# A change to a kernel

A Trainium2 kernel in raw Bass for eight cores. Each change is traced through the code before it is run; then its result is given, and at the end why.

## The inputs

From the reference program:

~~~python
kernel_name = 'mk_adaln_d1_jaxref_r4_1b4b87'
~~~

The reference program's inputs, by name, type and shape, before any split over the cores:

~~~text
L0_attn_x: float32 [8, 512, 512]
L0_attn_Wk: float32 [512, 512]
L0_attn_Wv: float32 [512, 512]
L0_attn_Wr: float32 [512, 512]
L0_attn_Wo: float32 [512, 512]
L0_attn_time_decay: float32 [16, 32]
L0_attn_time_first: float32 [16, 32]
L0_ffn_w_gate_up: float32 [4096, 512]
L0_ffn_w_proj: float32 [512, 2048]
L0_c: float32 [8, 512]
L0_wmod: float32 [512, 3072]
~~~

## The kernel

This version passes the check below. Parts that the changes do not touch are left out, as marked.

~~~python
import math
from contextlib import ExitStack
import concourse.bass as bass
from concourse import mybir
F32 = mybir.dt.float32
F32R = mybir.dt.float32r
BF16 = mybir.dt.bfloat16
ALU = mybir.AluOpType
ACT = mybir.ActivationFunctionType
CORES = 8
P = 128
T = 512
D = 512
HID = 2048
KD = D // P
TT = T // P
HALF = T // 2
GROUP = 64
NJ = HID // P
BLOCK = 1024
PIECE = 512
N_MOD = 6 * KD
RING_MOD = 4
RING_RAW = 3
RING_GU = 6
RING_Q = 5
RING_SCALE = 3
RING_HID = 3
LN_EPS = 1e-5
DEN_EPS = 1e-6
W_MIN, W_MAX = math.exp(-10.0), math.exp(10.0)
RMS_EPS = 2.0 ** -23
SCALE_MIN = 1.0011717677116394e-08
SA = tuple(2 * k for k in range(KD))
CA = tuple(2 * k + 1 for k in range(KD))
GA, SB, CB, GB = (tuple(range(2 * KD + n * KD, 3 * KD + n * KD)) for n in range(4))
SHARED_MODS = SB + CB[:2] + GB
VECTOR_CB = CB[2:]
LATE_COLUMNS = (2, 3)
BLOCKS = [("gu", 0), ("gu", 1)]
for i in range(NJ // 2 - 1):
    BLOCKS += [("gu", 2 * i + 2), ("proj", i), ("gu", 2 * i + 3)]
BLOCKS += [("proj", NJ // 2 - 1)]
POSITION = {blk: q for q, blk in enumerate(BLOCKS)}
N_BLOCKS = len(BLOCKS)
ATTN_BLOCKS = 5
PIECES = 3
LATE_BLOCKS = range(3, ATTN_BLOCKS)
POOL_SIGNS = [0, 2, 3, 4] + [q for q in range(ATTN_BLOCKS, N_BLOCKS) if BLOCKS[q][0] == "proj"]
VECTOR_SIGNS = [q for q in range(N_BLOCKS) if q not in POOL_SIGNS]
STEPS_BEFORE = 2 * (ATTN_BLOCKS + 1) + 1
GB_BESIDE = {10: GB[:2], 12: GB[2:]}
POOL_OUT = (1, 2)
VECTOR_OUT = (0, 3)
KVR_PARTS = [(c, ws) for c in (0, 1) for ws in (slice(0, 1), slice(1, 3))] + [(c, slice(0, 3)) for c in range(2, KD)]
FIRST_PRODUCTS = []
for k in range(KD):
    FIRST_PRODUCTS += [(0, 0, k, (0, 1, 2)), (0, 1, k, (0,))]
    if k > 0:
        FIRST_PRODUCTS += [(1, 0, k - 1, (0, 1, 2))]
FIRST_PRODUCTS += [(1, 0, KD - 1, (0, 1, 2))] + [(0, 1, k, (w,)) for w in (1, 2) for k in range(KD)]
T1_BANKS = (0, 1, 2, 7)
KVR_BANKS = ((3, 4, 5), (0, 1, 2))
Y_BANKS = (3, 4, 5, 6)
BCAST_BANK = 6
MEAN_BANK = 7
T2_BANKS = ((0, 1), (2, 3))
UP_BANKS = (4, 5, 6)
HOLD_BANKS = (6, 2)
WARM_UP, WARM_UP_AGAIN, HOLD_ROWS, HOLD_HALF = 90, 12, 48, 18
def attn_ffn_block(nc, x, c_row, wmod_t, w_kvr, w_o, blocks, decay_in, first_in, out):
    x_v = x.rearrange("(t p) d -> t p d", p=P)
    out_v = out.rearrange("(t p) d -> t p d", p=P)
    wmod_v = wmod_t.rearrange("(i n) p d -> i p n d", n=2)
    with ExitStack() as ctx:
        def sem(name):
            return ctx.enter_context(nc.semaphore(name))
        def keep(name, shape, dt, stack=ctx):
            return stack.enter_context(nc.sbuf_tensor(name, shape, dt))
        bank = [ctx.enter_context(nc.psum_tensor(f"bank{n}", [P, PIECE], F32)) for n in range(8)]
        with ExitStack() as early:
            kvr_hi = keep("kvr_hi", [P, KD, 3, KD, P], F32R, early)
            kvr_raw = keep("kvr_raw", [P, KD, 3, KD, P], F32, early)
        with ExitStack() as early:
            keep("kvr_hi_again", [P, KD, 3, KD, P], F32, early)
            kvr_lo = keep("kvr_lo", [P, KD, 3, KD, P], F32R, early)
        wq_proj = keep("wq_proj", [P, NJ // 2, 2, PIECE], F32R)
        h2 = keep("h2", [P, 2, KD, T], F32R)
        wo_hi = keep("wo_hi", [P, KD, D], F32R)
# ... lines 90 to 117 left out
        raw = keep("raw", [P, RING_RAW, BLOCK], F32)
        q_abs = keep("q_abs", [P, RING_Q, BLOCK], BF16)
        q_sign = keep("q_sign", [P, RING_Q, BLOCK], BF16)
        q_scale = keep("q_scale", [P, RING_SCALE, BLOCK], BF16)
        q_mask = keep("q_mask", [P, BLOCK], BF16)
# ... lines 123 to 174 left out
        h2f_ready = sem("h2f_ready")
        h2f_late_ready = sem("h2f_late_ready")
        h2_hi_ready = sem("h2_hi_ready")
        h2_lo_ready = sem("h2_lo_ready")
        kvr_hi_ready = sem("kvr_hi_ready")
        rv_hi_ready = sem("rv_hi_ready")
        kvr_lo_ready = sem("kvr_lo_ready")
        kvr_filled = sem("kvr_filled")
        exp_ready = sem("exp_ready")
        er_ready = sem("er_ready")
        clip_done = sem("clip_done")
        first_done = sem("first_done")
        den_done = sem("den_done")
        er1_ready = sem("er1_ready")
        wv_ready = sem("wv_ready")
        num_done = sem("num_done")
        prod_done = sem("prod_done")
        rec_done = sem("rec_done")
        rwf_ready = sem("rwf_ready")
        rw_hi_ready = sem("rw_hi_ready")
        rw_lo_ready = sem("rw_lo_ready")
        last_hid_lo_ready = sem("last_hid_lo_ready")
        last_ssq_ready = sem("last_ssq_ready")
        last_ready = sem("last_ready")
        last_lo_ready = sem("last_lo_ready")
        wo_scaled = sem("wo_scaled")
        wo_hi_ready = sem("wo_hi_ready")
        wo_lo_ready = sem("wo_lo_ready")
        y_filled = sem("y_filled")
        x2_ready = sem("x2_ready")
        abs_ready = sem("abs_ready")
        sign_ready = sem("sign_ready")
        mean_filled = sem("mean_filled")
        mean_read = sem("mean_read")
        scale_ready = sem("scale_ready")
        rest_ready = sem("rest_ready")
        mask_ready = sem("mask_ready")
        value_ready = sem("value_ready")
        masked = sem("masked")
        pool_wq_ready = sem("pool_wq_ready")
        vector_wq_ready = sem("vector_wq_ready")
        up_filled = sem("up_filled")
        silu_ready = sem("silu_ready")
        hid_ready = sem("hid_ready")
        hi_ready = sem("hi_ready")
        lo_ready = sem("lo_ready")
        sq_ready = sem("sq_ready")
        ssq_ready = sem("ssq_ready")
        down_done = sem("down_done")
        ssq_filled = sem("ssq_filled")
        ms_ready = sem("ms_ready")
        inv_ready = sem("inv_ready")
        out_filled = sem("out_filled")
        out_scaled = sem("out_scaled")
        out_rooted = sem("out_rooted")
        vector_out_ready = sem("vector_out_ready")
        pool_out_ready = sem("pool_out_ready")
        def gu_place(j):
            return (j + 2) % RING_GU
        def wait_wq(engine, q):
            if q in POOL_SIGNS:
                engine.wait_ge(pool_wq_ready, POOL_SIGNS.index(q) + 1)
            else:
                engine.wait_ge(vector_wq_ready, VECTOR_SIGNS.index(q) + 1)
        def wait_kvr_hi(engine, n):
            if n == 1:
                engine.wait_ge(rv_hi_ready, 1)
            else:
                engine.wait_ge(kvr_hi_ready, n + 1 if n == 0 else n)
        def quantized_place(engine, q):
            kind, n = BLOCKS[q]
            if kind == "gu":
                if n >= RING_GU:
                    engine.wait_ge(up_filled, 2 * (n - RING_GU) + 2)
                return wq_gu[:, gu_place(n)].rearrange("p k g n -> p (k g n)")
            engine.wait_ge(kvr_filled, 3 * KD)
            return wq_proj[:, n].rearrange("p a n -> p (a n)")
        def beside(j, first, count):
            return range(min(first + PIECES * max(j - 1, 0), count), min(first + PIECES * j, count))
        def pieces_beside(j):
            return beside(j, 2 * ATTN_BLOCKS, 2 * N_BLOCKS)
        def late_column(k):
            return stage[:, k - LATE_COLUMNS[0], 0:HALF]
        def columns_2_bank(n, k):
            return bank[T2_BANKS[n][k // 2]][:, (k % 2) * HALF:(k % 2 + 1) * HALF]
        def half_of(rows, k, n):
            return rows[:, k, n * HALF:(n + 1) * HALF]
        block = ctx.enter_context(nc.Block())
        @block.sync
        def _(sp):
            def load_wmod(i):
                if i >= RING_MOD:
                    last = 2 * (i - RING_MOD) + 1
                    if last in SHARED_MODS:
                        sp.wait_ge(mod_sums, SHARED_MODS.index(last) + 1)
                    else:
                        sp.wait_ge(mod_done, last + 1)
                sp.dma_start(wmod_sb[:, i % RING_MOD], wmod_v[i]).then_inc(wmod_in[i % RING_MOD], 16)
            def load_kvr(n):
                c, ws = KVR_PARTS[n]
                sp.dma_start(kvr_raw[:, c, ws], w_kvr[c][:, ws]).then_inc(kvr_in[n], 16)
            def load_raw(q):
                if q >= RING_RAW:
                    sp.wait_ge(sign_ready, q - RING_RAW + 1)
                sp.dma_start(raw[:, q % RING_RAW], blocks[q]).then_inc(raw_in[q % RING_RAW], 16)
            for t in range(TT):
# ... lines 281 to 303 left out
            load_wmod(9)
            for q in range(3, N_BLOCKS):
                load_raw(q)
                if q == ATTN_BLOCKS + 2:
                    load_wmod(10)
                    load_wmod(11)
# ... lines 310 to 316 left out
        def _(pe):
            def mean_of_groups(q, piece):
                pe.wait_ge(abs_ready, q + 1)
                if 2 * q + piece > 0:
                    pe.wait_ge(mean_read, 2 * q + piece)
                nc.tensor.matmul(bank[MEAN_BANK][:], group_mean[:], q_abs[:, q % RING_Q, piece * PIECE:(piece + 1) * PIECE],
                                 start=True, stop=True).then_inc(mean_filled, 1)
            def broadcast_gate(n, into):
                pe.wait_ge(diag_ready, (n + 1) * KD)
                for k in range(KD):
                    mm = nc.tensor.matmul(bank[into][:, k * P:(k + 1) * P], ones[:], diag[:, k, :],
                                          start=True, stop=True)
                mm.then_inc(bcast_filled, 1)
            def kvr_part(c, w):
                return [n for n, (cn, ws) in enumerate(KVR_PARTS) if cn == c and ws.start <= w < ws.stop][0]
            def first_kvr_tiles():
                for hp, wp, k, ws in FIRST_PRODUCTS:
                    for w in ws:
                        if (wp, w) == (0, 0):
                            if hp == 0:
                                pe.wait_ge(h_hi_ready, k + 1)
                            elif k < 2:
                                pe.wait_ge(h_lo_ready, k + 1)
                            else:
                                pe.wait_ge(h_lo_late_ready, k - 1)
                        if hp == 0 and k == 0 and w < 2:
                            if wp:
                                pe.wait_ge(kvr_lo_ready, kvr_part(0, w) + 1)
                            else:
                                wait_kvr_hi(pe, kvr_part(0, w))
                        last_one = (hp, wp, k) == ((1, 0, KD - 1) if w == 0 else (0, 1, KD - 1))
                        mm = nc.tensor.matmul(bank[KVR_BANKS[0][w]][:], (kvr_hi, kvr_lo)[wp][:, 0, w, k, :], h[:, hp, k, :],
                                              start=(hp, wp, k) == (0, 0, 0), stop=last_one)
                        if last_one:
                            mm.then_inc(kvr_filled, 1)
            def kvr_tile(c, w):
                into = bank[KVR_BANKS[c % 2][w]]
                products = ((0, 0), (1, 0), (0, 1)) if c == 1 else ((0, 0), (0, 1), (1, 0))
                for hp, wp in products:
                    if hp == 0 and w == KVR_PARTS[kvr_part(c, w)][1].start:
                        if wp:
                            pe.wait_ge(kvr_lo_ready, kvr_part(c, w) + 1)
                        else:
                            wait_kvr_hi(pe, kvr_part(c, w))
                    for k in range(KD):
                        if c == 1 and (hp, wp, k) == (0, 0, 0):
                            pe.wait_ge(hf_late_ready if w == 2 else hf_ready, 1 if w == 2 else w + 1)
                        first_one, last_one = (hp, wp, k) == (0, 0, 0), (hp, wp) == products[-1] and k == KD - 1
                        mm = nc.tensor.matmul(into[:], (kvr_hi, kvr_lo)[wp][:, c, w, k, :], h[:, hp, k, :],
                                              start=first_one, stop=last_one)
                mm.then_inc(kvr_filled, 1)
            def project(t, c):
                for rp, op in ((0, 0), (1, 0), (0, 1)):
                    mm = nc.tensor.matmul(bank[Y_BANKS[t]][:], rw[:, rp, c, t * P:(t + 1) * P], (wo_hi, wo_lo)[op][:, c, :],
                                          start=(c == 0 and rp == 0 and op == 0), stop=(c == KD - 1 and op == 1))
                if c == KD - 1:
                    mm.then_inc(y_filled, 1)
            def rows_2(n):
                for t in (0, 1):
                    pe.wait_ge(xn_ready, TT + 2 * n + t + 1)
                    for k in range(KD):
                        into = bank[T2_BANKS[n][k // 2]]
                        col = (k % 2) * HALF + t * P
                        mm = nc.tensor.transpose(into[:, col:col + P], xn2[:, 2 * n + t, k * P:(k + 1) * P], ident[:])
                        if t == 1:
                            mm.then_inc(t2_filled, 1)
            def up_tile(n, amid=()):
                j, g = divmod(n, 2)
                wait_wq(pe, POSITION["gu", j])
                if n >= 3:
                    pe.wait_ge(hid_ready if (n - 3) % 2 else silu_ready, (n - 3) // 2 + 1)
                for part in range(2):
                    for k in range(KD):
# ... lines 390 to 395 left out
            def first_tiles(half, part):
                tokens = slice(half * HALF, (half + 1) * HALF)
                for k in range(KD):
                    pe.wait_ge((h2_hi_ready, h2_lo_ready)[part], half * KD + k + 1)
                    if half == 0 and part == 0 and k == 0:
                        wait_wq(pe, POSITION["gu", 0])
                    for g in range(2):
                        mm = nc.tensor.matmul(bank[UP_BANKS[g]][:, tokens], wq_gu[:, gu_place(0), k, g, :],
                                              h2[:, part, k, tokens], start=(part == 0 and k == 0),
                                              stop=(part == 1 and k == KD - 1))
                        if half == 1 and part == 1 and k == KD - 1:
                            mm.then_inc(up_filled, 1)
            def down_tile(j, t):
                for part in range(2):
                    mm = nc.tensor.matmul(bank[t][:], hid_s[:, j % RING_HID, part, t * P:(t + 1) * P],
                                          wq_proj[:, j // 2, j % 2, :],
                                          start=(j == 0 and part == 0), stop=(j == NJ - 1 and part == 1))
                return mm
            def wait_down(j):
                wait_wq(pe, POSITION["proj", j // 2])
                pe.wait_ge(lo_ready, j + 1)
            def hold_clock(count, into):
                for _ in range(count):
                    nc.tensor.matmul(bank[into][:, 0:P], group_mean[:], group_mean[:], start=True, stop=True)
# ... lines 420 to 445 left out
            for c in range(KD):
# ... lines 447 to 449 left out
                if c < KD - 1:
                    pe.wait_ge(rw_lo_ready, c + 1)
                else:
                    pe.wait_ge(last_lo_ready, 1)
                for t in range(TT):
# ... lines 455 to 470 left out
            for j in range(NJ):
                pieces = [divmod(p, 2) for p in pieces_beside(j)]
                sooner = 1 if j < 2 else 0
                if j > 0:
                    up_tile(2 * j, pieces[:sooner])
# ... lines 476 to 481 left out
                if j >= 2:
# ... lines 483 to 488 left out
                    mm.then_inc(down_done, 1)
                else:
                    for q, piece in pieces[2:3]:
                        mean_of_groups(q, piece)
            pe.wait_ge(mean_read, 2 * N_BLOCKS)
            broadcast_gate(1, MEAN_BANK)
            wait_down(NJ - 2)
# ... lines 496 to 507 left out
        def _(act):
            def magnitude(q):
                act.wait_ge(raw_in[q % RING_RAW], (q // RING_RAW + 1) * 16)
                if q >= RING_Q:
                    wait_wq(act, q - RING_Q)
                nc.scalar.activation(q_abs[:, q % RING_Q, :], raw[:, q % RING_RAW], ACT.Abs).then_inc(abs_ready, 1)
            def sign_of(q):
                nc.scalar.activation(q_sign[:, q % RING_Q, :], raw[:, q % RING_RAW], ACT.Sign).then_inc(sign_ready, 1)
            def abs_and_sign(q):
                magnitude(q)
                sign_of(q)
            def take_mean(q, piece):
                act.wait_ge(mean_filled, 2 * q + piece + 1)
                if q >= RING_SCALE and piece == 0:
                    act.wait_ge(value_ready, q - RING_SCALE + 1)
                nc.scalar.activation(q_scale[:, q % RING_SCALE, piece * PIECE:(piece + 1) * PIECE], bank[MEAN_BANK][:],
                                     ACT.Copy).then_inc(mean_read, 1)
            def split_hi(n):
                c, ws = KVR_PARTS[n]
                act.wait_ge(kvr_in[n], 16)
                nc.scalar.activation(kvr_hi[:, c, ws], kvr_raw[:, c, ws], ACT.Copy).then_inc(kvr_hi_ready, 1)
            def take_gate(n, rows, into):
                act.wait_ge(bcast_filled, n + 1)
                nc.scalar.activation(rows[:], bank[into][:], ACT.Copy).then_inc(bcast_read, 1)
# ... lines 532 to 534 left out
            def columns_hi(k):
                act.wait_ge(t1_filled, k + 1)
                act.wait_ge(mod_done, 2 * k + 2)
                nc.scalar.activation(h[:, 0, k, :], bank[T1_BANKS[k]][:], ACT.Identity, scale=mod[:, CA[k]:CA[k] + 1],
                                     bias=mod[:, SA[k]:SA[k] + 1]).then_inc(h_hi_ready, 1)
            def columns(k):
                nc.scalar.activation(stage[:, k % 2, :], bank[T1_BANKS[k]][:], ACT.Identity, scale=mod[:, CA[k]:CA[k] + 1],
                                     bias=mod[:, SA[k]:SA[k] + 1]).then_inc(hf_ready, 1)
# ... lines 543 to 556 left out
            def exp_k(c):
                act.wait_ge(kvr_filled, 3 * c + 1)
                if c >= 2:
                    act.wait_ge(wv_ready, c - 1)
                nc.scalar.activation(kw[:, c % 2, :], bank[KVR_BANKS[c % 2][0]][:], ACT.Exp).then_inc(exp_ready, 1)
            def exp_r(c):
                act.wait_ge(kvr_filled, 3 * c + 2)
                if c >= 2:
                    act.wait_ge(prod_done, c - 1)
                e = er[:, c % 2, :]
                nc.scalar.activation(e, bank[KVR_BANKS[c % 2][1]][:], ACT.Exp, scale=-1.0).then_inc(er_ready, 1)
                act.wait_ge(er_ready, c + 1)
                nc.scalar.activation(e, e, ACT.Copy, bias=1.0).then_inc(er1_ready, 1)
            def split_rw_hi(c):
                if c < KD - 1:
                    act.wait_ge(rwf_ready, c + 1)
                else:
                    act.wait_ge(last_ready, 1)
                nc.scalar.activation(rw[:, 0, c, :], stage[:, c % 2, :], ACT.Copy).then_inc(rw_hi_ready, 1)
            def split_wo_hi(k):
                act.wait_ge(wo_scaled, k + 1)
                nc.scalar.activation(wo_hi[:, k, :], wo_raw[:, k, :], ACT.Copy).then_inc(wo_hi_ready, 1)
            def sum_products(n):
                act.wait_ge(mod_products, SHARED_MODS.index(n) + 1)
                w = wmod_sb[:, n // 2 % RING_MOD, n % 2, :]
                nc.scalar.activation(w, w, ACT.Copy, accum_out=mod[:, n:n + 1]).then_inc(mod_sums, 1)
            def diagonals(n, cols):
                act.wait_ge(gate_step, 4 * n + 4)
                if n > 0:
                    act.wait_ge(bcast_filled, n)
                for k in range(KD):
                    nc.scalar.activation(diag[:, k, :], ident[:], ACT.Copy,
                                         scale=mod[:, cols[k]:cols[k] + 1]).then_inc(diag_ready, 1)
# ... lines 590 to 629 left out
            sum_products(CB[1])
            act.wait_ge(mod_sums, SHARED_MODS.index(CB[1]) + 1)
            nc.scalar.activation(mod[:, CB[0]:CB[1] + 1], mod[:, CB[0]:CB[1] + 1], ACT.Copy, bias=1.0).then_inc(cb_ready, 1)
            sign_of(5)
            def columns_2(n, k, out, done):
                act.wait_ge(t2_filled, n * KD + 2 * (k // 2) + 2)
                if k < 2:
                    act.wait_ge(cb_ready, 1)
                else:
                    act.wait_ge(mod_done, GA[-1] + 1 + len(VECTOR_CB))
                nc.scalar.activation(out, columns_2_bank(n, k), ACT.Identity, scale=mod[:, CB[k]:CB[k] + 1],
                                     bias=mod[:, SB[k]:SB[k] + 1]).then_inc(done, 1)
            for n in range(2):
                for k in range(KD):
                    if n > 0 and k == LATE_COLUMNS[0]:
                        act.wait_ge(h2f_late_ready, len(LATE_COLUMNS))
                    columns_2(n, k, half_of(h2[:, 0], k, n), h2_hi_ready)
                    if n > 0 and k not in LATE_COLUMNS:
                        act.wait_ge(h2_lo_ready, k + 1)
                        columns_2(n, k, h2f[:, k, :], h2f_ready)
# ... lines 650 to 654 left out
            def split_hid(j):
                act.wait_ge(hid_ready, j + 1)
                if j >= RING_HID:
                    act.wait_ge(down_done, j - RING_HID + 1)
                nc.scalar.activation(hid_s[:, j % RING_HID, 0, :], hid[:, j % 2, :], ACT.Copy).then_inc(hi_ready, 1)
            def square(j):
                if j >= 3:
                    act.wait_ge(ssq_ready, j - 2)
                nc.scalar.activation(ssq[:] if j == 0 else hid_sq[:, j % 2, :], hid[:, j % 2, :],
                                     ACT.Square).then_inc(sq_ready, 1)
            def weight_step(u):
                (sign_of if u % 2 else magnitude)(u // 2)
            for j in range(NJ):
                pieces = [divmod(p, 2) for p in pieces_beside(j)]
                steps = list(beside(j, STEPS_BEFORE, 2 * N_BLOCKS))
                if j == 1:
                    take_mean(*pieces[0])
# ... lines 672 to 675 left out
                if j == 0:
                    take_mean(4, 1)
                    magnitude(6)
                for q, piece in pieces[0:1] if j > 1 else ():
                    take_mean(q, piece)
                for u in steps[0:1]:
# ... lines 682 to 704 left out
        def _(dve):
# ... lines 706 to 711 left out
            def row_stats(s, rows):
                nc.vector.bn_stats(ln_st[:, s, :], rows).then_inc(ln_stats, 1)
            def variance(lo, hi):
                dve.wait_ge(ln_stats, hi)
                for s in range(lo, hi):
                    nc.vector.bn_aggr(ln_mv[:, s, :], ln_st[:, s, :]).then_inc(ln_step, 1)
                dve.wait_ge(ln_step, hi)
                nc.vector.tensor_scalar(ln_ve[:, lo:hi], ln_mv[:, lo:hi, 1], LN_EPS, None, ALU.add).then_inc(ln_var, 1)
            def normalize(s, dst, rows):
                nc.vector.tensor_scalar(dst, rows, ln_mv[:, s, 0:1], rstd[:, s:s + 1],
                                        ALU.subtract, ALU.mult).then_inc(xn_ready, 1)
            def modulation(n, start=0.0):
                dve.wait_ge(wmod_in[n // 2 % RING_MOD], (n // 2 // RING_MOD + 1) * 16)
                w = wmod_sb[:, n // 2 % RING_MOD, n % 2, :]
                nc.vector.tensor_tensor_reduce(w, w, c_silu[:], 1.0, start, ALU.mult, ALU.add,
                                               mod[:, n:n + 1]).then_inc(mod_done, 1)
            def clamp(n, cols):
                gate, s = mod[:, cols[0]:cols[-1] + 1], sign[:, n, :]
                nc.vector.tensor_scalar(s, gate, 0.0, 2.0, ALU.is_ge, ALU.mult).then_inc(gate_step, 1)
                dve.wait_ge(gate_step, 4 * n + 1)
                nc.vector.tensor_scalar(s, s, -1.0, None, ALU.add).then_inc(gate_step, 1)
                dve.wait_ge(gate_step, 4 * n + 2)
                nc.vector.tensor_tensor(gate, gate, s, ALU.mult).then_inc(gate_step, 1)
                dve.wait_ge(gate_step, 4 * n + 3)
                nc.vector.scalar_tensor_tensor(out=gate, in0=gate, scalar=0.25, in1=s, op0=ALU.max,
                                               op1=ALU.mult).then_inc(gate_step, 1)
            def clamp_scale(q):
                s = q_scale[:, q % RING_SCALE, :]
                dve.wait_ge(mean_read, 2 * q + 2)
                nc.vector.tensor_scalar(s, s, SCALE_MIN, None, ALU.max).then_inc(scale_ready, 1)
            def rest(q):
                s = q_scale[:, q % RING_SCALE, :]
                dve.wait_ge(scale_ready, q + 1)
                nc.vector.tensor_tensor(s, s, q_abs[:, q % RING_Q, :], ALU.subtract).then_inc(rest_ready, 1)
            def edge(q):
                dve.wait_ge(rest_ready, q + 1)
                nc.vector.tensor_tensor(q_mask[:], q_scale[:, q % RING_SCALE, :], q_abs[:, q % RING_Q, :],
                                        ALU.is_lt).then_inc(mask_ready, 1)
            def value(q):
                a = q_abs[:, q % RING_Q, :]
                dve.wait_ge(rest_ready, q + 1)
                nc.vector.tensor_tensor(a, a, q_scale[:, q % RING_SCALE, :], ALU.add).then_inc(value_ready, 1)
            def mask(q):
                a = q_abs[:, q % RING_Q, :]
                dve.wait_ge(mask_ready, q + 1)
                dve.wait_ge(value_ready, q + 1)
                nc.vector.tensor_tensor(a, a, q_mask[:], ALU.mult).then_inc(masked, 1)
            def signed(q):
                dst = quantized_place(dve, q)
                dve.wait_ge(masked, q + 1)
                dve.wait_ge(sign_ready, q + 1)
                nc.vector.tensor_tensor(dst, q_abs[:, q % RING_Q, :], q_sign[:, q % RING_Q, :],
                                        ALU.mult).then_inc(vector_wq_ready, 1)
            def begin(q):
                clamp_scale(q)
                mask(q - 1)
            def finish(q):
                rest(q)
                if q - 1 in VECTOR_SIGNS:
                    signed(q - 1)
                edge(q)
                value(q)
            for t in range(TT):
                dve.wait_ge(x_in[t], 16)
                row_stats(t, xs[:, t])
            variance(0, TT)
            dve.wait_ge(silu_c, 1)
            modulation(SA[0])
            modulation(CA[0], 1.0)
            dve.wait_ge(ln_rstd, 1)
            for t in range(TT):
                normalize(t, xn1[:, t, :], xs[:, t, :])
            for k in range(1, KD):
                modulation(SA[k])
                modulation(CA[k], 1.0)
                if k == 1:
                    c, ws = KVR_PARTS[1]
                    dve.wait_ge(kvr_in[1], 16)
                    nc.vector.tensor_copy(kvr_hi[:, c, ws], kvr_raw[:, c, ws]).then_inc(rv_hi_ready, 1)
            k = 2
            dve.wait_ge(h_hi_ready, k + 1)
            dve.wait_ge(h_lo_ready, 1)
            nc.vector.tensor_scalar(stage[:, k % 2, :], bank[T1_BANKS[k]][:], mod[:, CA[k]:CA[k] + 1],
                                    mod[:, SA[k]:SA[k] + 1], ALU.mult, ALU.add).then_inc(hf_late_ready, 1)
            for k in (2, 3):
                if k == 2:
                    dve.wait_ge(hf_late_ready, 1)
                else:
                    dve.wait_ge(hf_ready, 3)
                nc.vector.tensor_tensor(h[:, 1, k, :], stage[:, k % 2, :], h[:, 0, k, :].bitcast(F32),
                                        ALU.subtract).then_inc(h_lo_late_ready, 1)
            for n in GA:
                modulation(n)
            dve.wait_ge(decay_ready, 2)
            def weights_and_den(c):
                k_w = kw[:, c % 2, :]
                dve.wait_ge(exp_ready, c + 1)
                nc.vector.tensor_scalar(k_w, k_w, W_MIN, W_MAX, ALU.max, ALU.min).then_inc(clip_done, 1)
                dve.wait_ge(clip_done, c + 1)
                nc.vector.tensor_tensor(k_w[:, 0:1], k_w[:, 0:1], first[:, c:c + 1], ALU.mult).then_inc(first_done, 1)
                dve.wait_ge(first_done, c + 1)
                if c >= 2:
                    dve.wait_ge(rwf_ready, c - 1)
                nc.vector.tensor_tensor_scan(den[:, c % 2, :], decay[:, c:c + 1].to_broadcast([P, T]), k_w, 0.0,
                                             ALU.mult, ALU.add).then_inc(den_done, 1)
            def denominator(c):
                d = den[:, c % 2, :]
                dve.wait_ge(er1_ready, c + 1)
                dve.wait_ge(den_done, c + 1)
                nc.vector.scalar_tensor_tensor(out=d, in0=d, scalar=DEN_EPS, in1=er[:, c % 2, :], op0=ALU.add,
                                               op1=ALU.mult).then_inc(prod_done, 1)
                dve.wait_ge(prod_done, c + 1)
                nc.vector.reciprocal(d, d).then_inc(rec_done, 1)
            def numerator(c):
                dve.wait_ge(kvr_filled, 3 * c + 3)
                nc.vector.tensor_tensor(wv[:], bank[KVR_BANKS[c % 2][2]][:], kw[:, c % 2, :], ALU.mult).then_inc(wv_ready, 1)
                dve.wait_ge(wv_ready, c + 1)
                nc.vector.tensor_tensor_scan(num[:, c % 2, :], decay[:, c:c + 1].to_broadcast([P, T]), wv[:], 0.0,
                                             ALU.mult, ALU.add).then_inc(num_done, 1)
            for c in range(KD):
                weights_and_den(c)
                denominator(c)
                numerator(c)
                if c == 0:
                    clamp(0, GA)
                if c == 1:
                    clamp_scale(0)
                    rest(0)
                    edge(0)
                    value(0)
                    mask(0)
            c = KD - 1
            dve.wait_ge(rec_done, KD)
            dve.wait_ge(num_done, KD)
            dve.wait_ge(rw_lo_ready, KD - 2)
            nc.vector.tensor_tensor(stage[:, c % 2, :], num[:, c % 2, :], den[:, c % 2, :], ALU.mult).then_inc(last_ready, 1)
            modulation(VECTOR_CB[0], 1.0)
            dve.wait_ge(rw_hi_ready, KD)
            nc.vector.tensor_tensor(rw[:, 1, c, :], stage[:, c % 2, :], rw[:, 0, c, :].bitcast(F32),
                                    ALU.subtract).then_inc(last_lo_ready, 1)
            def residual(t):
                dve.wait_ge(y_filled, t + 1)
                nc.vector.tensor_tensor(xs[:, t], bank[Y_BANKS[t]][:], xs[:, t], ALU.add).then_inc(x2_ready, 1)
            def stats_2(t):
                dve.wait_ge(x2_ready, t + 1)
                row_stats(TT + t, xs[:, t])
            def normalize_half(n):
                dve.wait_ge(ln_rstd, 2 + n)
                for t in (2 * n, 2 * n + 1):
                    normalize(TT + t, xn2[:, t, :], xs[:, t, :])
            modulation(VECTOR_CB[1], 1.0)
            clamp_scale(1)
            residual(0)
            residual(1)
            stats_2(0)
            stats_2(1)
            variance(TT, TT + 2)
            residual(2)
            rest(1)
            normalize_half(0)
            residual(3)
            stats_2(2)
            stats_2(3)
            variance(TT + 2, 2 * TT)
            edge(1)
            normalize_half(1)
            value(1)
            for k in LATE_COLUMNS:
                dve.wait_ge(t2_filled, 2 * KD)
                dve.wait_ge(mod_sums, SHARED_MODS.index(SB[k]) + 1)
                dve.wait_ge(mod_done, GA[-1] + 1 + len(VECTOR_CB))
                nc.vector.tensor_scalar(late_column(k), columns_2_bank(1, k), mod[:, CB[k]:CB[k] + 1],
                                        mod[:, SB[k]:SB[k] + 1], ALU.mult, ALU.add).then_inc(h2f_late_ready, 1)
            for q in range(2, LATE_BLOCKS[0]):
                begin(q)
                finish(q)
            for j in range(NJ):
                late = LATE_BLOCKS[j:j + 1]
                for q in late:
                    begin(q)
                if j == NJ - 2:
                    mask(N_BLOCKS - 1)
                dve.wait_ge(up_filled, 2 * j + 2)
                dve.wait_ge(silu_ready, j + 1)
                if j >= 2:
                    dve.wait_ge(lo_ready, j - 1)
                    dve.wait_ge(sq_ready, j - 1)
                nc.vector.tensor_tensor(hid[:, j % 2, :], bank[UP_BANKS[(2 * j + 1) % 3]][:], sg[:, j % 2, :],
                                        ALU.mult).then_inc(hid_ready, 1)
                for q in late:
                    finish(q)
                for p in pieces_beside(j):
                    if p % 2:
                        begin(p // 2)
                        finish(p // 2)
                if j == NJ - 2:
                    dve.wait_ge(mod_sums, len(SHARED_MODS))
                    clamp(1, GB)
            def add_last_squares(n):
                dve.wait_ge(sq_ready, NJ - 1 + n)
                nc.vector.tensor_tensor(ssq[:], ssq[:], hid_sq[:, (NJ - 2 + n) % 2, :], ALU.add).then_inc(last_ssq_ready, 1)
            dve.wait_ge(ssq_ready, NJ - 3)
            add_last_squares(0)
            j = NJ - 1
            dve.wait_ge(hi_ready, j + 1)
            nc.vector.tensor_tensor(hid_s[:, j % RING_HID, 1, :], hid[:, j % 2, :],
                                    hid_s[:, j % RING_HID, 0, :].bitcast(F32), ALU.subtract).then_inc(last_hid_lo_ready, 1)
            dve.wait_ge(last_ssq_ready, 1)
            add_last_squares(1)
            def scale_out(t):
                dve.wait_ge(out_filled, t + 1)
                nc.vector.tensor_tensor(xn2[:, t, :], bank[t][:], gb_rows[:], ALU.mult).then_inc(out_scaled, 1)
            def add_residual(t):
                dve.wait_ge(inv_ready, 1)
                dve.wait_ge(out_scaled, t + 1)
                nc.vector.scalar_tensor_tensor(out=xs[:, t], in0=xn2[:, t, :], scalar=inv[:, t:t + 1], in1=xs[:, t],
                                               op0=ALU.mult, op1=ALU.add).then_inc(vector_out_ready, 1)
            dve.wait_ge(bcast_read, 2)
            for t in range(TT):
                scale_out(t)
                if t == 0:
                    dve.wait_ge(ssq_filled, 1)
                    nc.vector.tensor_scalar(ms[:], bank[MEAN_BANK][:, 0:TT], 1.0 / HID, RMS_EPS,
                                            ALU.mult, ALU.add).then_inc(ms_ready, 1)
                if t - 1 in VECTOR_OUT:
                    add_residual(t - 1)
            add_residual(TT - 1)
        @block.gpsimd
        def _(pool):
            nc.gpsimd.memset(ident[:], 0.0).then_inc(ident_zero, 1)
            pool.wait_ge(ident_zero, 1)
            nc.gpsimd.affine_select(out=ident[:], in_=ident[:], compare_op=ALU.not_equal, fill=1.0, base=0,
                                    pattern=[[-1, P]], channel_multiplier=1).then_inc(consts, 1)
            def root(call, lo, hi):
                pool.wait_ge(ln_var, call + 1)
                nc.gpsimd.tensor_tensor(rstd[:, lo:hi], ln_ve[:, lo:hi], minus_half[:, 0:hi - lo],
                                        ALU.pow).then_inc(ln_rstd, 1)
            def split_lo(n):
                c, ws = KVR_PARTS[n]
                wait_kvr_hi(pool, n)
                nc.gpsimd.tensor_tensor(kvr_lo[:, c, ws], kvr_raw[:, c, ws], kvr_hi[:, c, ws].bitcast(F32),
                                        ALU.subtract).then_inc(kvr_lo_ready, 1)
            def quantized(q):
                dst = quantized_place(pool, q)
                pool.wait_ge(masked, q + 1)
                pool.wait_ge(sign_ready, q + 1)
                nc.gpsimd.tensor_tensor(dst, q_abs[:, q % RING_Q, :], q_sign[:, q % RING_Q, :],
                                        ALU.mult).then_inc(pool_wq_ready, 1)
            pool.wait_ge(consts, 5)
            root(0, 0, TT)
            split_lo(0)
            for k in (0, 1):
                pool.wait_ge(hf_ready, k + 1)
                nc.gpsimd.tensor_tensor(h[:, 1, k, :], stage[:, k % 2, :], h[:, 0, k, :].bitcast(F32),
                                        ALU.subtract).then_inc(h_lo_ready, 1)
            def quotient(c):
                pool.wait_ge(rec_done, c + 1)
                pool.wait_ge(num_done, c + 1)
                if c >= 2:
                    pool.wait_ge(rw_hi_ready, c - 1)
                nc.gpsimd.tensor_tensor(stage[:, c % 2, :], num[:, c % 2, :], den[:, c % 2, :],
                                        ALU.mult).then_inc(rwf_ready, 1)
            def split_rw_lo(c):
                pool.wait_ge(rw_hi_ready, c + 1)
                nc.gpsimd.tensor_tensor(rw[:, 1, c, :], stage[:, c % 2, :], rw[:, 0, c, :].bitcast(F32),
                                        ALU.subtract).then_inc(rw_lo_ready, 1)
            def mod_product(n):
                pool.wait_ge(wmod_in[n // 2 % RING_MOD], (n // 2 // RING_MOD + 1) * 16)
                w = wmod_sb[:, n // 2 % RING_MOD, n % 2, :]
                nc.gpsimd.tensor_tensor(w, w, c_silu[:], ALU.mult).then_inc(mod_products, 1)
            for n in range(1, 4):
                split_lo(n)
            mod_product(SB[0])
            mod_product(SB[1])
            split_lo(4)
            quotient(0)
            split_lo(5)
            pool.wait_ge(wo_in, 16)
            pool.wait_ge(bcast_read, 1)
            for k in range(KD):
                nc.gpsimd.tensor_tensor(wo_raw[:, k, :], wo_raw[:, k, :], ga_rows[:], ALU.mult).then_inc(wo_scaled, 1)
            split_rw_lo(0)
            quotient(1)
            def split_wo_lo(k):
                pool.wait_ge(wo_hi_ready, k + 1)
                nc.gpsimd.tensor_tensor(wo_lo[:, k, :], wo_raw[:, k, :], wo_hi[:, k, :].bitcast(F32),
                                        ALU.subtract).then_inc(wo_lo_ready, 1)
            split_wo_lo(0)
            split_rw_lo(1)
            split_wo_lo(1)
            quotient(2)
            split_wo_lo(2)
            split_rw_lo(2)
            split_wo_lo(3)
            quantized(0)
            for n in SB[2:] + CB[:2]:
                mod_product(n)
            root(1, TT, TT + 2)
            root(2, TT + 2, 2 * TT)
            for n in range(2):
                for k in range(KD):
                    if n > 0 and k in LATE_COLUMNS:
                        column = late_column(k)
                        pool.wait_ge(h2f_late_ready, k - LATE_COLUMNS[0] + 1)
                        pool.wait_ge(h2_hi_ready, n * KD + k + 1)
                    else:
                        column = h2f[:, k, :]
                        pool.wait_ge(h2f_ready, n * KD + k + 1)
                    nc.gpsimd.tensor_tensor(half_of(h2[:, 1], k, n), column, half_of(h2[:, 0], k, n).bitcast(F32),
                                            ALU.subtract).then_inc(h2_lo_ready, 1)
            def add_squares(j):
                pool.wait_ge(sq_ready, j + 1)
                if j > 1:
                    pool.wait_ge(ssq_ready, j - 1)
                nc.gpsimd.tensor_tensor(ssq[:], ssq[:], hid_sq[:, j % 2, :], ALU.add).then_inc(ssq_ready, 1)
            def split_hid_lo(j):
                pool.wait_ge(hi_ready, j + 1)
                nc.gpsimd.tensor_tensor(hid_s[:, j % RING_HID, 1, :], hid[:, j % 2, :],
                                        hid_s[:, j % RING_HID, 0, :].bitcast(F32), ALU.subtract).then_inc(lo_ready, 1)
            def masked_before(j):
                if j == 0:
                    return range(LATE_BLOCKS[0] - 1, LATE_BLOCKS[0])
                if j == 1:
                    return LATE_BLOCKS
                return [p // 2 - 1 for p in pieces_beside(j - 1) if p % 2 and p // 2 > ATTN_BLOCKS]
            for j in range(NJ):
                if j > 0:
                    split_hid_lo(j - 1)
                for q in masked_before(j):
                    if q in POOL_SIGNS:
                        quantized(q)
                if 1 < j < NJ - 1:
                    add_squares(j - 1)
                for n in GB_BESIDE.get(j, ()):
                    mod_product(n)
                if j == NJ - 2:
                    quantized(N_BLOCKS - 1)
            pool.wait_ge(ms_ready, 1)
            nc.gpsimd.tensor_tensor(inv[:], ms[:], minus_half[:], ALU.pow).then_inc(inv_ready, 1)
            for n, t in enumerate(POOL_OUT):
                pool.wait_ge(out_rooted, n + 1)
                nc.gpsimd.tensor_tensor(xs[:, t], xn2[:, t, :], xs[:, t], ALU.add).then_inc(pool_out_ready, 1)
def kernel(L0_attn_x, L0_attn_Wk, L0_attn_Wv, L0_attn_Wr, L0_attn_Wo, L0_attn_time_decay, L0_attn_time_first,
           L0_ffn_w_gate_up, L0_ffn_w_proj, L0_c, L0_wmod):
    import numpy as np
    import concourse.bacc as bacc
    from concourse.bass_utils import run_bass_kernel_spmd
    x, c = np.asarray(L0_attn_x), np.asarray(L0_c)
    kvr = np.stack([np.asarray(w).reshape(KD, P, KD, P) for w in (L0_attn_Wk, L0_attn_Wr, L0_attn_Wv)])
    gate_up = np.asarray(L0_ffn_w_gate_up).reshape(2, NJ, P, KD, P).transpose(1, 4, 3, 0, 2).reshape(NJ, P, BLOCK)
    proj = np.asarray(L0_ffn_w_proj).reshape(D, NJ // 2, 2, P).transpose(1, 3, 2, 0).reshape(NJ // 2, P, BLOCK)
    wmod = np.asarray(L0_wmod).T.reshape(6, KD, P, D)
    sa, ca, ga, sb, cb, gb = range(6)
    order = [(m, k) for k in range(KD) for m in (sa, ca)] + [(m, k) for m in (ga, sb, cb, gb) for k in range(KD)]
    shared = {
        "wmod_t": np.stack([wmod[m, k] for m, k in order]),
        "w_kvr": kvr.transpose(1, 4, 0, 3, 2),
        "w_o": np.asarray(L0_attn_Wo).T.reshape(KD, P, D).transpose(1, 0, 2),
        "blocks": np.stack([gate_up[n] if kind == "gu" else proj[n] for kind, n in BLOCKS]),
        "decay_in": np.asarray(L0_attn_time_decay).reshape(KD, P).T,
        "first_in": np.asarray(L0_attn_time_first).reshape(KD, P).T,
    }
    shared = {n: np.ascontiguousarray(a) for n, a in shared.items()}
    per_core = [{f"in_{n}": a for n, a in {"x": np.ascontiguousarray(x[b]), "c_row": np.ascontiguousarray(c[b:b + 1]),
                                           **shared}.items()} for b in range(CORES)]
    nc = bacc.Bacc("TRN2", target_bir_lowering=False, num_devices=1)
    args = [nc.dram_tensor(n, a.shape, mybir.dt.from_np(a.dtype), kind="ExternalInput").ap()
            for n, a in per_core[0].items()]
    out = nc.dram_tensor("out", (T, D), F32, kind="ExternalOutput").ap()
    attn_ffn_block(nc, *args, out)
    r = run_bass_kernel_spmd(nc, per_core, core_ids=list(range(CORES)))
    return np.stack([r.results[b]["out"] for b in range(CORES)])
~~~

## The check

Each version is built for the chip and then run in the instruction-level simulator with its race detector on. The run must end, and the outputs must be finite and agree with the reference within bounds. A version can fail by a data race, a semaphore race, a deadlock, NaN or inf, wrong values, a read of memory that it has not written, or a refusal by the build. The simulator fills memory that was never written with NaN and refuses most reads of bytes that still belong to an earlier tile.

## Change 1, to the kernel above

~~~diff
--- before.py
+++ after.py
@@ -46,8 +46,6 @@
 ATTN_BLOCKS = 5
 PIECES = 3
 LATE_BLOCKS = range(3, ATTN_BLOCKS)
-POOL_SIGNS = [0, 2, 3, 4] + [q for q in range(ATTN_BLOCKS, N_BLOCKS) if BLOCKS[q][0] == "proj"]
-VECTOR_SIGNS = [q for q in range(N_BLOCKS) if q not in POOL_SIGNS]
 STEPS_BEFORE = 2 * (ATTN_BLOCKS + 1) + 1
 GB_BESIDE = {10: GB[:2], 12: GB[2:]}
 POOL_OUT = (1, 2)
@@ -211,8 +209,8 @@
         mask_ready = sem("mask_ready")
         value_ready = sem("value_ready")
         masked = sem("masked")
-        pool_wq_ready = sem("pool_wq_ready")
-        vector_wq_ready = sem("vector_wq_ready")
+        signed_ready = sem("signed_ready")
+        wq_landed = [sem(f"wq_landed{i}") for i in range(RING_Q)]
         up_filled = sem("up_filled")
         silu_ready = sem("silu_ready")
         hid_ready = sem("hid_ready")
@@ -232,10 +230,7 @@
         def gu_place(j):
             return (j + 2) % RING_GU
         def wait_wq(engine, q):
-            if q in POOL_SIGNS:
-                engine.wait_ge(pool_wq_ready, POOL_SIGNS.index(q) + 1)
-            else:
-                engine.wait_ge(vector_wq_ready, VECTOR_SIGNS.index(q) + 1)
+            engine.wait_ge(wq_landed[q % RING_Q], (q // RING_Q + 1) * 16)
         def wait_kvr_hi(engine, n):
             if n == 1:
                 engine.wait_ge(rv_hi_ready, 1)
@@ -757,17 +752,16 @@
                 dve.wait_ge(value_ready, q + 1)
                 nc.vector.tensor_tensor(a, a, q_mask[:], ALU.mult).then_inc(masked, 1)
             def signed(q):
-                dst = quantized_place(dve, q)
+                a = q_abs[:, q % RING_Q, :]
                 dve.wait_ge(masked, q + 1)
                 dve.wait_ge(sign_ready, q + 1)
-                nc.vector.tensor_tensor(dst, q_abs[:, q % RING_Q, :], q_sign[:, q % RING_Q, :],
-                                        ALU.mult).then_inc(vector_wq_ready, 1)
+                nc.vector.tensor_tensor(a, a, q_sign[:, q % RING_Q, :], ALU.mult).then_inc(signed_ready, 1)
             def begin(q):
                 clamp_scale(q)
                 mask(q - 1)
             def finish(q):
                 rest(q)
-                if q - 1 in VECTOR_SIGNS:
+                if q > 1:
                     signed(q - 1)
                 edge(q)
                 value(q)
@@ -840,6 +834,7 @@
                     edge(0)
                     value(0)
                     mask(0)
+                    signed(0)
             c = KD - 1
             dve.wait_ge(rec_done, KD)
             dve.wait_ge(num_done, KD)
@@ -891,6 +886,7 @@
                     begin(q)
                 if j == NJ - 2:
                     mask(N_BLOCKS - 1)
+                    signed(N_BLOCKS - 1)
                 dve.wait_ge(up_filled, 2 * j + 2)
                 dve.wait_ge(silu_ready, j + 1)
                 if j >= 2:
@@ -953,10 +949,8 @@
                                         ALU.subtract).then_inc(kvr_lo_ready, 1)
             def quantized(q):
                 dst = quantized_place(pool, q)
-                pool.wait_ge(masked, q + 1)
-                pool.wait_ge(sign_ready, q + 1)
-                nc.gpsimd.tensor_tensor(dst, q_abs[:, q % RING_Q, :], q_sign[:, q % RING_Q, :],
-                                        ALU.mult).then_inc(pool_wq_ready, 1)
+                pool.wait_ge(signed_ready, q + 1)
+                nc.gpsimd.dma_start(dst, q_abs[:, q % RING_Q, :]).then_inc(wq_landed[q % RING_Q], 16)
             pool.wait_ge(consts, 5)
             root(0, 0, TT)
             split_lo(0)
@@ -1030,7 +1024,7 @@
                                         hid_s[:, j % RING_HID, 0, :].bitcast(F32), ALU.subtract).then_inc(lo_ready, 1)
             def masked_before(j):
                 if j == 0:
-                    return range(LATE_BLOCKS[0] - 1, LATE_BLOCKS[0])
+                    return range(1, LATE_BLOCKS[0])
                 if j == 1:
                     return LATE_BLOCKS
                 return [p // 2 - 1 for p in pieces_beside(j - 1) if p % 2 and p // 2 > ATTN_BLOCKS]
@@ -1038,8 +1032,7 @@
                 if j > 0:
                     split_hid_lo(j - 1)
                 for q in masked_before(j):
-                    if q in POOL_SIGNS:
-                        quantized(q)
+                    quantized(q)
                 if 1 < j < NJ - 1:
                     add_squares(j - 1)
                 for n in GB_BESIDE.get(j, ()):
~~~

### Trace

1. The hunks in order.
 - Constants: `POOL_SIGNS` and `VECTOR_SIGNS` go.
 - Semaphores: `pool_wq_ready` and `vector_wq_ready` go; `signed_ready` and five `wq_landed` arrive.
 - `wait_wq`: waits `wq_landed[q % 5] >= (q // 5 + 1) * 16`.
 - `signed(q)`: in place in `q_abs[q % 5]`, on the Vector engine.
 - `finish(q)`: signs q-1 for every q > 1.
 - `signed(0)` follows `mask(0)`; `signed(N_BLOCKS - 1)` follows `mask(N_BLOCKS - 1)`.
 - `quantized(q)`: a Pool-queue DMA from `q_abs` (BF16) to the `wq_gu` or `wq_proj` slot.
 - `masked_before(0)` becomes range(1, 3); the Pool loop no longer filters.

2. Is a name orphaned? The printed code used the removed names only in `wait_wq`, `finish`, `signed`, `quantized` and the Pool loop, all edited. The five names `wq_landed0..4` are distinct. The semaphore total grows by four (six added, two removed). The printed list is far below the 256 per core.

3. Is the DMA legal? Source is [128, 1024] BF16, destination [128, 1024] of the weight slot; `wq_proj` is F32R. The declaration of `wq_gu` is left out, but its view is flattened to 4*2*128 = 1024 elements. The Trainium skill (DMA: Bandwidth & Descriptors) says a cast during DMA is tied to SWDGE, and a float32r destination always casts. `nc.gpsimd.dma_start` is that path. Both sides are SBUF, dim 0 is the partitions, rows are contiguous: no partition step in a later dim. Values are products of a mask and a sign, which BF16 holds exactly. Legal.

4. Is every block signed once, in order? `signed(0)` is at c = 1. `finish(2)` signs 1. At j = 0 `finish(3)` signs 2; at j = 1 `finish(4)` signs 3, and pieces 10..12 hold odd 11, so `finish(5)` signs 4. j = 2: pieces 13..15 give 6, 7, signing 5, 6. j = 7: 28..30 give 14, signing 13. j = 12: 43..45 give 21, 22, signing 20, 21. j = 13: 46, 47 give 23, signing 22. j = 14 signs 23. So 24 increments in block order, and `signed_ready >= q + 1` names block q exactly.

5. Does Pool send each once? 0 before the loop; j = 0: 1, 2; j = 1: 3, 4; j = 2: piece 11 gives 5 > 5, false, none; j = 3: 5, 6; j = 4: 7; j = 5: 8, 9; j = 13: 20, 21; j = 14: 22 and then the explicit 23. All 24, each after its signing.

6. In-place hazards on `q_abs`. `mask(q)` writes, `signed(q)` waits `masked >= q + 1`, so the same-engine read after write is ordered. The PE's mean read precedes through `mean_read >= 2q + 2` in `clamp_scale`. `edge` and `value` are behind `mask`'s waits on `mask_ready` and `value_ready`. The DMA reads after `signed_ready`. The next writer is `magnitude(q + 5)`, which does `wait_wq(act, q)`: full 16 from the DMA. `q_sign[q % 5]` is read by `signed(q)`; `sign_of(q + 5)` follows `magnitude(q + 5)` on the same ACT queue, hence after the landing. Closed.

7. Can another increment meet a `wq_landed` wait? Blocks 0, 5, 10, 15, 20 share semaphore 0 with targets 16, 32, 48, 64, 80. The skill warns against two DMAs in flight on one semaphore. Block 5's DMA needs `signed(5)`, which needs `abs(5)`, which waited `wq_landed[0] >= 16`. So DMA 5 starts after DMA 0 counted fully. The same chain holds for every q and q + 5; there is one DMA in flight per semaphore.

8. Destination overwrite. For gu n >= 6, `quantized_place(pool, q)` waits `up_filled >= 2*(n - 6) + 2`, the last reader of that slot: n = 6 waits 2, n = 15 waits 20. For proj it waits `kvr_filled >= 12`, covering the kvr buffers under `wq_proj`. These waits now run on Pool, the DMA's issuer. The PE reads after `wait_wq`, hence after landing.

9. Does moving gu blocks to Pool deadlock the PE? gu4 is position 5, sent in Pool j = 3 after `split_hid_lo(2)`, which needs hid 2, hence gu2. The PE needs gu4 at j = 4. gu5 is position 7, Pool j = 4, needed at 5. gu9 is 13, Pool j = 8, needed at 9. gu15 is position 22, Pool j = 14, needed at 15. Each send needs only up-tiles of earlier j. gu1 (position 1) is sent in Pool j = 0 after the `h2_lo` loop, which needs ACT `columns_2` and not gu1. gu2 waits for `signed(2)` after hid 0, whose up-tile needs gu0. No cycle with the PE.

10. ACT against Pool. `steps` at j = 1 is 13..15: `magnitude(7)` needs block 2, Pool j = 0. At j = 0 `magnitude(6)` needs block 1, which Pool sends without any ACT j = 0 work. At j = 2, `magnitude(8)` and `magnitude(9)` need blocks 3, 4 from Pool j = 1, behind `split_hid_lo(0)`. At j = 3, u = 20 is `magnitude(10)`, needing block 5 from Pool j = 3, behind `split_hid_lo(2)`, which waits for ACT's `split_hid(2)`. If ACT ran `split_hid(2)` after u = 20, that would be a cycle. u = 20 is the second step of its trip, u = 24 at j = 4 (block 7) the third; the ACT lines placing `split_hid` are left out. Were `split_hid(j)` within trip j, or `split_hid(j-1)` before the later steps of trip j, nothing would loop. The printed lines show no cycle; this is the residual risk.

11. The first signing moved earlier: `signed(0)` at c = 1 waits `sign_ready >= 1`. ACT needs raw block 0 for it, which is loaded without a `sign_ready` wait. Its place in ACT's order is left out; `abs_and_sign` is defined as an adjacent pair, and nothing printed makes sign 0 depend on DVE c = 2. `signed(23)` at j = 14 needs `sign_of(23)`, u = 47, in ACT j = 12. `signed(6)` at j = 2 needs u = 13, ACT j = 1. Both are earlier.

12. Pool's delayed work: `add_squares(j - 1)` follows sends whose waits are DVE j-1 and up-tiles near j-5. `square(j)` needs `ssq_ready >= j - 2`, from Pool j-1. Closed. DVE locking the shared port may delay descriptors, which is speed only.

13. Weighing: counts, ring reuse, destination guards and cast legality all close. The riskiest new access is the DMA read of `q_abs[:, q % RING_Q, :]`, closed by `wait_wq(act, q - RING_Q)` in `magnitude`. The residual doubt is ACT's unseen order in step 10, a possible deadlock, and below that a builder objection to the cast. The forecast is a pass.

Verdict before the run: it passes the check (chance of passing: 73 in 100).

### Result

The version passed the check.

## Why change 1 passed

A near version deadlocked:

~~~text
DeadlockException: Deadlock detected!
simulate(): machine quiescent with 38 timeline(s) still parked — deadlock:
  core 0 I-1383: parked on SemWait { wait: SyncWait { sync_type: semaphore, id: 187, ant_name: Some("wq_landed0"), wait_mode: sem_ge_imm, wait_value: Some(16), wait_reg: None }, receive_overhead_ns: 8 }
  core 0 I-1931: parked on SemWait { wait: SyncWait { sync_type: semaphore, id: 138, ant_name: Some("ln_rstd"), wait_mode: sem_ge_imm, wait_value: Some(2), wait_reg: None }, receive_overhead_ns: 7 }
[cut]
~~~

From that version to this one:

~~~diff
--- before.py
+++ after.py
@@ -762,5 +762,5 @@
             def finish(q):
                 rest(q)
-                if q > 0:
+                if q > 1:
                     signed(q - 1)
                 edge(q)
@@ -835,4 +835,5 @@
                     value(0)
                     mask(0)
+                    signed(0)
             c = KD - 1
             dve.wait_ge(rec_done, KD)
@@ -1024,5 +1025,5 @@
             def masked_before(j):
                 if j == 0:
-                    return range(LATE_BLOCKS[0] - 1, LATE_BLOCKS[0])
+                    return range(1, LATE_BLOCKS[0])
                 if j == 1:
                     return LATE_BLOCKS
~~~

Block 0's chain is where it could most easily break. Pool runs `quantized(0)`, now waiting `signed_ready >= 1`, before `root(1, TT, TT + 2)`. DVE reaches `finish(2)` only after `normalize_half(0)`, which waits `ln_rstd >= 2`, a count that this root supplies. Since `finish` is first called with q = 2, it never signs block 0. `signed(0)` after `mask(0)` at c = 1 keeps the chain open.

The near version lacks that call. Its first increment of `signed_ready` would come from `signed(1)`, behind the very root that Pool could not reach. The message shows both ends: a wait for `wq_landed0` at 16, which block 0's DMA would supply, and I-1931 on `ln_rstd` at 2. Pool's own wait is not among the printed lines, but the code gives it: without `signed(0)`, Pool cannot pass `signed_ready >= 1` in `quantized(0)`.

`range(1, LATE_BLOCKS[0])` is needed too. With the old range block 1 is never sent, so `magnitude(6)`, waiting `wq_landed1 >= 16`, could be met only by block 6, which depends on it. That fault alone was not run.

The deciding rule comes from the code: every block must be signed and sent once, and its signing must not wait for anything that Pool does only after that block's send. Slot reuse holds because `magnitude` waits for the full 16, the landing rule stated on the DMA skill page.

The trace in hindsight. The forecast was right. Steps 4 and 5 decided it: blocks 0 to 23 recount to 24 signings and 24 sends, with `signed(0)` at c = 1 and block 1 in `range(1, 3)`. One detail in step 3 is false: the DMA's values are not products of a mask and a sign alone, since `value` first puts the rounded scale into `q_abs`, which `mask` and `signed` then multiply. The step's conclusion stands, because `q_abs` is already BF16 and its factors are 0, 1 or -1. The trace did not spell out the cycle through `root(1, TT, TT + 2)` that an absent `signed(0)` would make; step 9 covered only the later blocks. Steps 10 and 11 rested on the left-out ACT order, and step 3 on the unseen declaration of `wq_gu`. The pass settles, for the simulator, that the ACT order makes no deadlock and that the build accepts the casting DMA. It settles nothing about a chip.

To carry over. When a step taken by two engines is split into signing on one and sending on another, count each block through both, the first blocks outside the loop included. Check that the sender's first wait is met before the signer waits for anything that the sender supplies only after that wait.
